# Padded row layout for the V and X tiles that feed the pair products

A Trainium2 kernel in raw Bass, reviewed for correctness before it was run.

## The reference

~~~python
import numpy as np
import jax
import jax.numpy as jnp
def _softmax(x, axis=-1):
    return jax.nn.softmax(x, axis=axis)
def _gelu(x):
    return jax.nn.gelu(x, approximate=True)
def _silu(x):
    return jax.nn.silu(x)
def _sigmoid(x):
    return jax.nn.sigmoid(x)
def _layernorm(x, axis=-1, eps=1e-05):
    m = jnp.mean(x, axis=axis, keepdims=True)
    v = jnp.var(x, axis=axis, keepdims=True)
    return (x - m) / jnp.sqrt(v + eps)
def _scatter_add(tgt, idx, src, axis=0):
    return tgt.at[idx].add(src)
def _segment_sum(src, seg, n):
    return jax.ops.segment_sum(src, seg, n)
kernel_name = 'mk_rec_standalone_d1_rec_r8_4e0ca1'
def setup_inputs(seed: int=0):
    np.random.seed(seed)
    _w = jnp.asarray
    def _rec_inputs():
        import jax
        import jax.numpy as jnp
        _rk = jax.random.key(seed)
        r_x = jnp.stack([jax.random.randint(jax.random.fold_in(jax.random.fold_in(_rk, 1), 0), (2048,), 72, 99964, jnp.int32), jax.random.randint(jax.random.fold_in(jax.random.fold_in(_rk, 1), 1), (2048,), 78, 99917, jnp.int32), jax.random.randint(jax.random.fold_in(jax.random.fold_in(_rk, 1), 2), (2048,), 131, 99898, jnp.int32), jax.random.randint(jax.random.fold_in(jax.random.fold_in(_rk, 1), 3), (2048,), 78, 99862, jnp.int32), jax.random.randint(jax.random.fold_in(jax.random.fold_in(_rk, 1), 4), (2048,), 17, 99945, jnp.int32), jax.random.randint(jax.random.fold_in(jax.random.fold_in(_rk, 1), 5), (2048,), 152, 99949, jnp.int32), jax.random.randint(jax.random.fold_in(jax.random.fold_in(_rk, 1), 6), (2048,), 81, 99775, jnp.int32), jax.random.randint(jax.random.fold_in(jax.random.fold_in(_rk, 1), 7), (2048,), 79, 99885, jnp.int32), jax.random.randint(jax.random.fold_in(jax.random.fold_in(_rk, 1), 8), (2048,), 71, 99987, jnp.int32), jax.random.randint(jax.random.fold_in(jax.random.fold_in(_rk, 1), 9), (2048,), 29, 99954, jnp.int32), jax.random.randint(jax.random.fold_in(jax.random.fold_in(_rk, 1), 10), (2048,), 28, 99945, jnp.int32), jax.random.randint(jax.random.fold_in(jax.random.fold_in(_rk, 1), 11), (2048,), 55, 99939, jnp.int32), jax.random.randint(jax.random.fold_in(jax.random.fold_in(_rk, 1), 12), (2048,), 18, 99907, jnp.int32), jax.random.randint(jax.random.fold_in(jax.random.fold_in(_rk, 1), 13), (2048,), 3, 99946, jnp.int32), jax.random.randint(jax.random.fold_in(jax.random.fold_in(_rk, 1), 14), (2048,), 6, 99946, jnp.int32), jax.random.randint(jax.random.fold_in(jax.random.fold_in(_rk, 1), 15), (2048,), 190, 99935, jnp.int32), jax.random.randint(jax.random.fold_in(jax.random.fold_in(_rk, 1), 16), (2048,), 96, 99865, jnp.int32), jax.random.randint(jax.random.fold_in(jax.random.fold_in(_rk, 1), 17), (2048,), 20, 99964, jnp.int32), jax.random.randint(jax.random.fold_in(jax.random.fold_in(_rk, 1), 18), (2048,), 45, 99917, jnp.int32), jax.random.randint(jax.random.fold_in(jax.random.fold_in(_rk, 1), 19), (2048,), 32, 99942, jnp.int32), jax.random.randint(jax.random.fold_in(jax.random.fold_in(_rk, 1), 20), (2048,), 1, 99938, jnp.int32), jax.random.randint(jax.random.fold_in(jax.random.fold_in(_rk, 1), 21), (2048,), 5, 99978, jnp.int32), jax.random.randint(jax.random.fold_in(jax.random.fold_in(_rk, 1), 22), (2048,), 1, 12483, jnp.int32), jax.random.randint(jax.random.fold_in(jax.random.fold_in(_rk, 1), 23), (2048,), 131, 99973, jnp.int32), jax.random.randint(jax.random.fold_in(jax.random.fold_in(_rk, 1), 24), (2048,), 46, 99986, jnp.int32), jax.random.randint(jax.random.fold_in(jax.random.fold_in(_rk, 1), 25), (2048,), 11, 12488, jnp.int32), jax.random.randint(jax.random.fold_in(jax.random.fold_in(_rk, 1), 26), (2048,), 22, 99973, jnp.int32), jax.random.randint(jax.random.fold_in(jax.random.fold_in(_rk, 1), 27), (2048,), 33, 99714, jnp.int32), jax.random.randint(jax.random.fold_in(jax.random.fold_in(_rk, 1), 28), (2048,), 39, 99987, jnp.int32), jax.random.randint(jax.random.fold_in(jax.random.fold_in(_rk, 1), 29), (2048,), 97, 99990, jnp.int32), jax.random.randint(jax.random.fold_in(jax.random.fold_in(_rk, 1), 30), (2048,), 15, 99971, jnp.int32), jax.random.randint(jax.random.fold_in(jax.random.fold_in(_rk, 1), 31), (2048,), 14, 99990, jnp.int32)], axis=0)
        return r_x
    r_x = _rec_inputs()
    def _L0_rec_setup():
        import jax, jax.numpy as jnp
        import numpy as np
        F = 32
        B = 256
        K = 64
        H = 64
        VOCAB = 12500
        key = jax.random.key(seed)
        ks = jax.random.split(key, 7)
        x = jax.random.randint(ks[0], (F, B), 0, VOCAB)
        emb_v = jax.random.normal(ks[1], (VOCAB, K), jnp.float32) * 0.05
        at_w = jax.random.normal(ks[2], (K, H), jnp.float32) * 0.1
        at_b = jnp.zeros((H,), jnp.float32)
        at_h = jax.random.normal(ks[3], (H, 1), jnp.float32) * 0.1
        p = jax.random.normal(ks[4], (K, 1), jnp.float32) * 0.1
        w0 = jnp.zeros((), jnp.float32)
        w1 = jax.random.normal(ks[5], (VOCAB, 1), jnp.float32) * 0.05
        return {'x': x, 'emb_v': emb_v, 'at_w': at_w, 'at_b': at_b, 'at_h': at_h, 'p': p, 'w0': w0, 'w1': w1}
    _L0_rec_all = _L0_rec_setup()
    _L0_rec_in = {k: v for k, v in _L0_rec_all.items() if k in ('emb_v', 'at_w', 'at_b', 'at_h', 'p', 'w0', 'w1')}
    del _L0_rec_all
    return {'r_x': r_x, 'L0_rec_emb_v': _L0_rec_in['emb_v'], 'L0_rec_at_w': _L0_rec_in['at_w'], 'L0_rec_at_b': _L0_rec_in['at_b'], 'L0_rec_at_h': _L0_rec_in['at_h'], 'L0_rec_p': _L0_rec_in['p'], 'L0_rec_w0': _L0_rec_in['w0'], 'L0_rec_w1': _L0_rec_in['w1']}
def reference(r_x, L0_rec_emb_v, L0_rec_at_w, L0_rec_at_b, L0_rec_at_h, L0_rec_p, L0_rec_w0, L0_rec_w1):
    import jax
    import jax.numpy as jnp
    def _L0_rec_ref(x, emb_v, at_w, at_b, at_h, p, w0, w1):
        import jax, jax.numpy as jnp
        import numpy as np
        F = 32
        B = 256
        K = 64
        H = 64
        VOCAB = 12500
        V = emb_v[x]
        iu, ju = np.triu_indices(F, k=1)
        VV = V[iu] * V[ju]
        hid = jax.nn.relu(jnp.einsum('pbk,kh->pbh', VV, at_w) + at_b)
        score = jnp.einsum('pbh,ho->pbo', hid, at_h)
        pooled = jnp.sum(VV * score, axis=0)
        at_fm_score = pooled @ p
        fm1 = w0 + jnp.sum(w1[x], axis=0)
        logit = at_fm_score + fm1
        prob = jax.nn.sigmoid(logit)
        return prob
    y = _L0_rec_ref(r_x, L0_rec_emb_v, L0_rec_at_w, L0_rec_at_b, L0_rec_at_h, L0_rec_p, L0_rec_w0, L0_rec_w1)
    return y
_drawn_inputs = setup_inputs
def setup_inputs(seed=0):
    import zlib
    import numpy as np
    out = dict(_drawn_inputs(seed))
    spreads = {'L0_rec_at_b': (0.0, 0.8)}
    factors = {'L0_rec_emb_v': 5.784,
     'L0_rec_at_w': 8.0,
     'L0_rec_at_h': 8.0,
     'L0_rec_p': 7.795,
     'L0_rec_w1': 7.883}
    for name, (base, spread) in spreads.items():
        noise = np.random.default_rng([zlib.crc32(name.encode()), seed]).standard_normal(out[name].shape)
        drawn = base * np.exp(spread * noise) if base else spread * noise
        out[name] = jnp.asarray(drawn.astype(out[name].dtype))
    for name, factor in factors.items():
        out[name] = (out[name] * factor).astype(out[name].dtype)
    return out
~~~

## The kernel before

This version read memory that it had not written, or went out of bounds:

~~~text
RuntimeError: Attempt to read data for sbuf tensor V0 (id: 37) accessed memory that's partially uninitialized
~~~

~~~python
import itertools
from contextlib import ExitStack
import concourse.bass as bass
from concourse import mybir
FIELDS, BATCH, EMB, HID, VOCAB = 32, 2048, 64, 64, 12500
QUARTERS = 4
NB = BATCH // QUARTERS
NM = NB // QUARTERS
FILL_M = 4
FILLS = NM // FILL_M
GROUP = FILL_M * QUARTERS
TILES = 2 * FILL_M
GATHERS = 2 * TILES
STEPS = FIELDS // 4
ROUNDS = 2 * STEPS
PAIRS = FIELDS - 1
COLS = GROUP * PAIRS
BANK = GROUP * FIELDS
ORDER = [(s, g) for s in range(STEPS) for g in range(2)]
FIRST_ORDER = [(s, g) for g in range(2) for s in range(STEPS // 2)] + ORDER[ROUNDS // 2:]
TURN_BEFORE, LATE_TURN = 6, 12
LATE_FILLS = (1, 2)
LOOP_BEFORE = 2
SCORED_AFTER = {5: (-1, (6, 7)), 11: (0, (0, 1, 2)), 15: (0, (3, 4, 5))}
LAST_STEPS = (6, 7)
X_SLOTS, H_SLOTS, Z_SLOTS = 4, 8, 3
RAW_SLOT = 4
HALF_FIELDS = FIELDS // 2
ROW = EMB + 1
EMB_AT, W1_AT = (1, 0), (0, EMB)
JOINT = EMB + 2
RUN = VOCAB // 128 // 4 * 4
PIECES = 4
PIECE = RUN // PIECES
MAIN = 128 * RUN
TAIL_RUN = 4
PLAIN_FILLS = 1
TAIL = (VOCAB - MAIN) // TAIL_RUN
GROUP_AFTER = (0, 3, 7, 10)
LANES, IN_FLIGHT, HELD_FILLS = 4, 3, 4
def segments(s):
    low = 2 * s
    return [(low, low + 1, low + 1, PAIRS - low), (HALF_FIELDS + low, HALF_FIELDS - 1, 0, low + 1)]
def run_of(tile, offset, dims):
    flat = tile[:, :]
    return bass.AP(flat.tensor, offset, [list(flat.ap[0])] + dims)
def turn_before(t):
    return LATE_TURN if isinstance(t, int) and t in LATE_FILLS else TURN_BEFORE
def z_slot(t, r):
    return (r if r < turn_before(t) else r + 1) % Z_SLOTS
TURN_SLOT = TURN_BEFORE % Z_SLOTS
def z_before(t, r):
    if r == 2:
        return -3
    if r < 2:
        return r - 2
    return r - 2 if turn_before(t) <= r < turn_before(t) + 2 else r - 3
def afm_kernel(nc, r_x, emb_v, at_w, at_b, at_h, p, w0, w1, out):
    fp32, bf16 = mybir.dt.float32, mybir.dt.bfloat16
    int32, uint32 = mybir.dt.int32, mybir.dt.uint32
    ALU = mybir.AluOpType
    ACT = mybir.ActivationFunctionType
    AX = mybir.AxisListType
    table = nc.dram_tensor("table", (VOCAB, JOINT), fp32, kind="Internal").ap()
    ctx = ExitStack()
    with ctx:
        def sb(name, shape, dt=fp32):
            return ctx.enter_context(nc.sbuf_tensor(name, shape, dt))
        def ps(name, shape):
            return ctx.enter_context(nc.psum_tensor(name, shape, fp32))
        def sem(name):
            return ctx.enter_context(nc.semaphore(name))
        w_sb = sb("w_sb", [128, HID])
        bias = sb("bias", [128, 1])
        hcol = sb("hcol", [128, 1])
        pcol = sb("pcol", [128, 1])
        pmask = sb("pmask", [128, 2])
        w0_sb = sb("w0_sb", [QUARTERS, 1])
        ident = sb("ident", [128, 128])
        score_w = sb("score_w", [128, STEPS, FIELDS])
        zeros = sb("zeros", [128, BANK], bf16)
        upper = sb("upper", [128, FIELDS])
        jrow_i = sb("jrow_i", [128, FIELDS], int32)
        prow_i = sb("prow_i", [128, 1], int32)
        step_i = sb("step_i", [128, STEPS, FIELDS // STEPS, STEPS], int32)
        own_step = sb("own_step", [128, STEPS, FIELDS])
        bits_i = sb("bits_i", [128, 4], int32)
        row_i = sb("row_i", [128, 1])
        row_q = sb("row_q", [128, 1])
        first_half = sb("first_half", [128, 1])
        upper_first = sb("upper_first", [128, FIELDS])
        lower_last = sb("lower_last", [128, HALF_FIELDS])
        pick_Q = sb("pick_Q", [128, QUARTERS])
        pick = sb("pick", [128, 2 * QUARTERS - 1])
        idx_raw = sb("idx_raw", [128, NB], int32)
        idx = sb("idx", [128, NB], uint32)
        joint_idx = sb("joint_idx", [128, NB], uint32)
        raw_w1 = sb("raw_w1", [128, RUN])
        joined = sb("joined", [128, RUN, JOINT])
        tail = sb("tail", [TAIL, TAIL_RUN, JOINT])
        tail_w1 = sb("tail_w1", [TAIL, TAIL_RUN])
        rows = [sb(f"rows{i}", [128, TILES, 2, ROW]) for i in range(2)]
        V_tile = [sb(f"V{i}", [128, 2 * BANK + 1]) for i in range(2)]
        V = [v[:, 0:2 * BANK].rearrange("p (b f) -> p b f", f=FIELDS) for v in V_tile]
        pV = sb("pV", [128, 2 * GROUP, 2, 2, FIELDS // 2])
        X_tile = sb("X", [128, X_SLOTS * 4 * BANK + 1])
        X = X_tile[:, 0:X_SLOTS * 4 * BANK].rearrange("p (s c b j) -> p s c b j", s=X_SLOTS, c=2, j=FIELDS)
        H = sb("H", [128, H_SLOTS, 2, 2 * COLS])
        raw = H[:, RAW_SLOT:H_SLOTS, :, :].rearrange("p s h c -> p (s h c)")[:, 0:RUN * EMB].rearrange("p (r e) -> p r e", e=EMB)
        gram = [sb(f"gram{i}", [128, GROUP, FIELDS]) for i in range(2)]
        gram_last = sb("gram_last", [128, GROUP, HALF_FIELDS])
        prod = sb("prod", [128, GROUP, FIELDS])
        idx_wrap, idx_sum = [z[:, :, :].rearrange("p b j -> p (b j)") for z in (gram[0], prod)]
        part = sb("part", [128, FILLS * GROUP])
        w1_all = sb("w1_all", [128, QUARTERS, NM])
        y_sb = sb("y_sb", [QUARTERS, QUARTERS, NM])
        warm = sb("warm", [QUARTERS, 1])
        Z = ps("Z", [128, Z_SLOTS, 2, BANK])
        SG = [ps(f"SG{i}", [128, GROUP, FIELDS]) for i in range(2)]
        logit = Z[0:QUARTERS, 0:2, :, 0:NM].rearrange("a s h m -> a (s h) m")
        idx_loaded = sem("idx_loaded")
        idx_chain = sem("idx_chain")
        idx_ready = sem("idx_ready")
        w1_loaded = sem("w1_loaded")
        raw_loaded = [sem(f"raw_loaded{k}") for k in range(PIECES)]
        rows_joined = [sem(f"rows_joined{k}") for k in range(PIECES)]
        tail_loaded = sem("tail_loaded")
        w1_joined = sem("w1_joined")
        table_stored = sem("table_stored")
        w_loaded = sem("w_loaded")
        h_loaded = sem("h_loaded")
        p_loaded = sem("p_loaded")
        bias_loaded = sem("bias_loaded")
        w0_loaded = sem("w0_loaded")
        zeros_ready = sem("zeros_ready")
        iotas_ready = sem("iotas_ready")
        mask_chain = sem("mask_chain")
        consts_ready = sem("consts_ready")
        pmask_ready = sem("pmask_ready")
        score_w_cleared = sem("score_w_cleared")
        ident_cleared = sem("ident_cleared")
        ident_ready = sem("ident_ready")
        w1_first = sem("w1_first")
        rows_landed = [sem(f"rows_landed{lane}") for lane in range(LANES)]
        first_turned = sem("first_turned")
        first_v = sem("first_v")
        rows_gathered = [sem(f"rows_gathered{i}") for i in range(2)]
        rows_turned = sem("rows_turned")
        w1_kept = sem("w1_kept")
        v_ready = sem("v_ready")
        pv_ready = sem("pv_ready")
        x_ready = sem("x_ready")
        z_ready = sem("z_ready")
        hid_ready = sem("hid_ready")
        scored = sem("scored")
        gram_ready = sem("gram_ready")
        gram_halves = sem("gram_halves")
        gram_masked = sem("gram_masked")
        prod_ready = sem("prod_ready")
        part_ready = sem("part_ready")
        sigmoid_loaded = sem("sigmoid_loaded")
        logit_ready = sem("logit_ready")
        y_ready = sem("y_ready")
        y_stored = sem("y_stored")
        block = ctx.enter_context(nc.Block())
        def over_fills(eng, fill):
            fill(0, 0, True, False)
            fill(1, 1, False, False)
            fill(2, 0, False, False)
            with eng.Fori(3, FILLS - 2, 2) as t:
                fill(t, 1, False, False)
                fill(t + 1, 0, False, False)
            fill(FILLS - 1, (FILLS - 1) % 2, False, True)
        def gathered(t, parity):
            return 16 * GATHERS // 2 * (t - parity - HELD_FILLS + 2)
        def landed(gathers):
            return 16 * gathers // LANES
        def piece(dram, k):
            return dram[0:MAIN, :].rearrange("(p r) k -> p r k", p=128)[:, k * PIECE:(k + 1) * PIECE, :]
        def last_rows(dram):
            return dram[MAIN:VOCAB, :].rearrange("(p r) k -> p r k", r=TAIL_RUN)
        def load_idx(eng, q):
            eng.dma_start(idx_raw[q * FIELDS:(q + 1) * FIELDS, :], r_x[:, q * NB:(q + 1) * NB]).then_inc(idx_loaded, 16)
        def load_piece(eng, k):
            eng.dma_start(raw[:, k * PIECE:(k + 1) * PIECE, :], piece(emb_v, k)).then_inc(raw_loaded[k], 16)
        def store_piece(eng, k):
            eng.dma_start(piece(table, k), joined[:, k * PIECE:(k + 1) * PIECE, :]).then_inc(table_stored, 16)
        @block.sync
        def _(sp):
            for q in range(QUARTERS // 2):
                load_idx(sp, q)
            for k in range(PIECES):
                load_piece(sp, k)
            sp.dma_start(tail[:, :, 1:1 + EMB], last_rows(emb_v)).then_inc(tail_loaded, 16)
            sp.wait_ge(w1_joined, 4)
            for k in range(PIECES):
                sp.wait_ge(rows_joined[k], 1)
                store_piece(sp, k)
            sp.wait_ge(tail_loaded, 16)
            sp.dma_start(last_rows(table), tail[:, :, :]).then_inc(table_stored, 16)
            sp.wait_ge(y_ready, 1)
            sp.dma_start(out.rearrange("(q a m) o -> a q (m o)", q=QUARTERS, a=QUARTERS), y_sb[:, :, :]).then_inc(y_stored, 16)
            sp.wait_ge(y_stored, 16)
        @block.gpsimd
        def _(pool):
            nc.gpsimd.iota(prow_i[:, :], pattern=[[0, 1]], base=0, channel_multiplier=1)
            nc.gpsimd.iota(step_i[:, :, :, :], pattern=[[1, STEPS], [0, FIELDS // STEPS], [-1, STEPS]], base=0,
                           channel_multiplier=0)
            nc.gpsimd.iota(jrow_i[:, :], pattern=[[1, FIELDS]], base=0, channel_multiplier=0).then_inc(iotas_ready, 1)
            nc.gpsimd.memset(ident[:, :], 0.0).then_inc(ident_cleared, 1)
            pool.wait_ge(ident_cleared, 1)
            nc.gpsimd.affine_select(out=ident[:, :], in_=ident[:, :], compare_op=ALU.not_equal, fill=1.0, base=0,
                                    pattern=[[-1, 128]], channel_multiplier=1).then_inc(ident_ready, 1)
            flat = table.rearrange("v (k o) -> (v k) o", o=1)
            def gather(t, paced=False):
                joint, held = t >= PLAIN_FILLS, t < HELD_FILLS
                source, at_rows = (flat, joint_idx) if joint else (emb_v, idx)
                for g in range(2):
                    for m in range(FILL_M):
                        if paced and g == 0 and m == 0:
                            pool.wait_ge(gram_ready, t - 1)
                        elif paced and m % 2 == 0:
                            pool.wait_ge(z_ready, ROUNDS * (t - 2) + GROUP_AFTER[2 * g + m // 2])
                        for half in range(2):
                            n = GATHERS * t + 2 * (FILL_M * g + m) + half
                            if held and n >= IN_FLIGHT:
                                pool.wait_ge(rows_landed[(n - IN_FLIGHT) % LANES], 16 * ((n - IN_FLIGHT) // LANES + 1))
                            col = (2 * half + g) * NM + t * FILL_M + m
                            c0, c1 = (0, ROW) if joint else (EMB_AT[half], EMB_AT[half] + EMB)
                            arrived = rows_landed[n % LANES] if held else rows_gathered[t % 2]
                            pool.indirect_dma_start(out=rows[t % 2][:, g * FILL_M + m, half, c0:c1], out_offset=None,
                                                    in_=source,
                                                    in_offset=bass.IndirectOffsetOnAxis(ap=at_rows[:, col:col + 1], axis=0)
                                                    ).then_inc(arrived, 16)
            plain_w1 = [(Q, n) for n in range(PLAIN_FILLS * FILL_M) for Q in range(QUARTERS)]
            def gather_w1(Q, n):
                at = bass.IndirectOffsetOnAxis(ap=idx[:, Q * NM + n:Q * NM + n + 1], axis=0)
                pool.indirect_dma_start(out=w1_all[:, Q, n:n + 1], out_offset=None, in_=w1, in_offset=at
                                        ).then_inc(w1_first, 16)
            pool.wait_ge(idx_ready, 1)
            gather(0)
            pool.wait_ge(idx_ready, 4)
            pool.wait_ge(table_stored, 16 * (PIECES + 1))
            gather(1)
            pool.wait_ge(first_turned, 2)
            gather(2)
            for t in range(3, FILLS):
                pool.wait_ge(rows_turned, t - 2)
                pool.wait_ge(w1_kept, 2 * (t - 1 - PLAIN_FILLS))
                gather(t, paced=True)
            for Q, n in plain_w1:
                gather_w1(Q, n)
        @block.vector
        def _(dve):
            nc.vector.memset(zeros[:, :], 0.0).then_inc(zeros_ready, 1)
            for tile in V_tile:
                nc.vector.memset(tile[:, 2 * BANK:2 * BANK + 1], 0.0)
            dve.wait_ge(idx_loaded, 16 * QUARTERS)
            for k, (m0, m1) in enumerate(((0, FILL_M), (FILL_M, NM))):
                raws, wrap, total, ok = [z[:, :].rearrange("p (a m) -> p a m", a=QUARTERS)[:, :, m0:m1]
                                         for z in (idx_raw, idx_wrap, idx_sum, idx)]
                nc.vector.tensor_scalar(wrap, raws, 0.0, float(VOCAB), ALU.is_lt, ALU.mult).then_inc(idx_chain, 1)
                dve.wait_ge(idx_chain, 2 * k + 1)
                nc.vector.tensor_tensor(total, raws, wrap, ALU.add).then_inc(idx_chain, 1)
                dve.wait_ge(idx_chain, 2 * k + 2)
                nc.vector.tensor_scalar(ok, total, 0.0, float(VOCAB - 1), ALU.max, ALU.min).then_inc(idx_ready, 1)
            dve.wait_ge(idx_ready, 2)
            for half in range(2):
                cols = slice(half * 2 * NM, (half + 1) * 2 * NM)
                nc.vector.tensor_scalar(joint_idx[:, cols], idx[:, cols], float(JOINT), float(half), ALU.mult, ALU.add
                                        ).then_inc(idx_ready, 1)
            dve.wait_ge(w1_loaded, 32)
            for c in (0, 1 + EMB):
                nc.vector.tensor_copy(joined[:, :, c], raw_w1[:, :]).then_inc(w1_joined, 1)
                nc.vector.tensor_copy(tail[:, :, c], tail_w1[:, :]).then_inc(w1_joined, 1)
            for k in range(PIECES):
                dve.wait_ge(raw_loaded[k], 16)
                r0, r1 = k * PIECE, (k + 1) * PIECE
                nc.vector.tensor_copy(joined[:, r0:r1, 1:1 + EMB], raw[:, r0:r1, :]).then_inc(rows_joined[k], 1)
            nc.vector.memset(score_w[:, :, :], 0.0).then_inc(score_w_cleared, 1)
            nc.vector.memset(pick[:, :], 0.0).then_inc(mask_chain, 1)
            dve.wait_ge(iotas_ready, 1)
            dve.wait_ge(mask_chain, 1)
            nc.vector.memset(pick[:, QUARTERS - 1:QUARTERS], 1.0)
            nc.vector.tensor_scalar(bits_i[:, 0:1], prow_i[:, :], 15, 1, ALU.bitwise_and, ALU.logical_shift_left)
            nc.vector.tensor_scalar(bits_i[:, 1:2], prow_i[:, :], 4, 1, ALU.logical_shift_right, ALU.bitwise_and)
            nc.vector.tensor_scalar(bits_i[:, 2:3], prow_i[:, :], 4, 2, ALU.logical_shift_right, ALU.bitwise_and)
            nc.vector.tensor_scalar(bits_i[:, 3:4], prow_i[:, :], 6, None, ALU.logical_shift_right).then_inc(mask_chain, 1)
            dve.wait_ge(mask_chain, 2)
            nc.vector.tensor_tensor(row_i[:, :], bits_i[:, 0:1], bits_i[:, 1:2], ALU.add)
            nc.vector.tensor_tensor(row_q[:, :], bits_i[:, 2:3], bits_i[:, 3:4], ALU.add).then_inc(mask_chain, 1)
            dve.wait_ge(mask_chain, 3)
            nc.vector.tensor_scalar(upper[:, :], jrow_i[:, :], row_i[:, :], None, ALU.is_gt)
            nc.vector.tensor_scalar(first_half[:, :], row_i[:, :], float(HALF_FIELDS), None, ALU.is_lt)
            nc.vector.tensor_scalar(lower_last[:, :], jrow_i[:, HALF_FIELDS:FIELDS], row_i[:, :], None, ALU.is_lt)
            nc.vector.tensor_scalar(own_step[:, :, :], step_i[:, :, :, :].rearrange("p s a e -> p s (a e)"), 0.0, None,
                                    ALU.is_equal)
            nc.vector.tensor_scalar(pick_Q[:, :], jrow_i[:, 0:QUARTERS], row_q[:, :], None, ALU.is_equal).then_inc(mask_chain, 1)
            nc.vector.memset(pmask[:, :], 0.0).then_inc(mask_chain, 1)
            dve.wait_ge(mask_chain, 4)
            nc.vector.tensor_scalar(upper_first[:, :], upper[:, :], first_half[:, :], None, ALU.mult).then_inc(mask_chain, 1)
            dve.wait_ge(mask_chain, 6)
            dve.wait_ge(p_loaded, 32)
            for half in range(2):
                rng = slice(64 * half, 64 * half + 64)
                last = nc.vector.tensor_copy(pmask[rng, half:half + 1], pcol[rng, :])
            last.then_inc(pmask_ready, 1)
            dve.wait_ge(score_w_cleared, 1)
            dve.wait_ge(h_loaded, 32)
            for half in range(2):
                rng = slice(64 * half, 64 * half + 64)
                own = slice(HALF_FIELDS * half, HALF_FIELDS * half + HALF_FIELDS)
                last = nc.vector.tensor_scalar(score_w[rng, :, own], own_step[rng, :, own], hcol[rng, 0:1], None, ALU.mult)
            last.then_inc(consts_ready, 1)
            def mask_gram(t, parity):
                dve.wait_ge(gram_ready, t + 1)
                last = HALF_FIELDS - 1
                nc.vector.tensor_tensor(gram_last[:, :, 0:last], SG[parity][:, :, HALF_FIELDS:FIELDS - 1],
                                        lower_last[:, 0:last].unsqueeze(1).to_broadcast([128, GROUP, last]), ALU.mult)
                nc.vector.tensor_tensor(gram[parity][:, :, 0:PAIRS], SG[parity][:, :, 1:FIELDS],
                                        upper_first[:, 1:FIELDS].unsqueeze(1).to_broadcast([128, GROUP, PAIRS]), ALU.mult
                                        ).then_inc(gram_halves, 1)
                dve.wait_ge(gram_halves, t + 1)
                nc.vector.tensor_tensor(gram[parity][:, :, 0:last], gram[parity][:, :, 0:last],
                                        gram_last[:, :, 0:last], ALU.add).then_inc(gram_masked, 1)
            def weigh(t, parity):
                dve.wait_ge(gram_masked, t + 1)
                dve.wait_ge(scored, STEPS * (t + 1))
                nc.vector.tensor_tensor(prod[:, :, 0:PAIRS], SG[parity][:, :, 0:PAIRS], gram[parity][:, :, 0:PAIRS],
                                        ALU.mult).then_inc(prod_ready, 1)
            def sum_pairs(t):
                dve.wait_ge(prod_ready, t + 1)
                nc.vector.tensor_reduce(part[:, bass.ds(t * GROUP, GROUP)], prod[:, :, 0:PAIRS], AX.X, ALU.add
                                        ).then_inc(part_ready, 1)
            def products(t, parity, first, last):
                if not first:
                    dve.wait_ge(v_ready, t)
                for r, (s, g) in enumerate(FIRST_ORDER if first else ORDER):
                    if first and r in (0, STEPS // 2):
                        dve.wait_ge(first_v, g + 1)
                    if r == 8:
                        mask_gram(t, parity)
                    if r == 10 and not first:
                        weigh(t - 1, 1 - parity)
                    if r == 12 and not first:
                        sum_pairs(t - 1)
                    if not first:
                        dve.wait_ge(z_ready, ROUNDS * t + r - 2 * X_SLOTS + 1)
                    elif s >= X_SLOTS:
                        dve.wait_ge(z_ready, FIRST_ORDER.index((s - X_SLOTS, g)) + 1)
                    x0, v0 = (4 * (s % X_SLOTS) + g) * BANK, g * BANK
                    for i, j, at, n in segments(s):
                        vj = run_of(V_tile[parity], v0 + j, [[1, 2], [FIELDS, GROUP], [1, n]])
                        vi = run_of(V_tile[parity], v0 + i, [[1, 2], [FIELDS, GROUP], [0, n]])
                        xo = run_of(X_tile, x0 + at, [[2 * BANK + 1, 2], [FIELDS, GROUP], [1, n]])
                        last_one = nc.vector.tensor_tensor(xo, vj, vi, ALU.mult)
                    last_one.then_inc(x_ready, 1)
            over_fills(dve, products)
            weigh(FILLS - 1, (FILLS - 1) % 2)
            sum_pairs(FILLS - 1)
        @block.scalar
        def _(act):
            def keep_v(t, parity):
                act.wait_ge(rows_turned, t)
                if not (isinstance(t, int) and t == 1):
                    act.wait_ge(x_ready, ROUNDS * (t - 1))
                    act.wait_ge(gram_ready, t - 1)
                nc.scalar.copy(V[parity][:, :, :], Z[:, TURN_SLOT, :, :].rearrange("p g (b f) -> p (g b) f", f=FIELDS)
                               ).then_inc(v_ready, 1)
            def keep_pv(t, parity, half):
                if isinstance(t, int) and t == 0:
                    act.wait_ge(first_v, 2)
                    act.wait_ge(pmask_ready, 1)
                else:
                    act.wait_ge(v_ready, t)
                    act.wait_ge(gram_ready, t)
                nc.scalar.activation(pV[:, :, half, :, :], V[parity][:, :, :].rearrange("p b (i c) -> p b c i", c=2),
                                     ACT.Copy, scale=pmask[:, half:half + 1]).then_inc(pv_ready, 1)
            def keep_w1(t, parity):
                for half in range(2):
                    src = rows[parity][:, :, half, W1_AT[half]].rearrange("p (g m) -> p g m", g=2)
                    nc.scalar.copy(w1_all[:, 2 * half:2 * half + 2, bass.ds(t * FILL_M, FILL_M)], src
                                   ).then_inc(w1_kept, 1)
            for q in range(QUARTERS // 2, QUARTERS):
                load_idx(nc.scalar, q)
            nc.scalar.dma_start(raw_w1[:, :], w1[0:MAIN, :].rearrange("(p r) o -> p (r o)", p=128)).then_inc(w1_loaded, 16)
            for half in range(2):
                lo, hi = half * 64, half * 64 + 64
                nc.scalar.dma_start(w_sb[lo:hi, :], at_w).then_inc(w_loaded, 16)
            for half in range(2):
                lo, hi = half * 64, half * 64 + 64
                nc.scalar.dma_start(bias[lo:hi, :], at_b.rearrange("(h o) -> h o", o=1)).then_inc(bias_loaded, 16)
                nc.scalar.dma_start(pcol[lo:hi, :], p).then_inc(p_loaded, 16)
                nc.scalar.dma_start(hcol[lo:hi, :], at_h).then_inc(h_loaded, 16)
            nc.scalar.dma_start(tail_w1[:, :], w1[MAIN:VOCAB, :].rearrange("(p r) o -> p (r o)", r=TAIL_RUN)).then_inc(w1_loaded, 16)
            nc.scalar.dma_start(w0_sb[:, :], w0.to_broadcast([QUARTERS, 1])).then_inc(w0_loaded, 16)
            act.wait_ge(ident_ready, 1)
            nc.scalar.activation(warm[:, :], ident[0:QUARTERS, 0:1], ACT.Sigmoid).then_inc(sigmoid_loaded, 1)
            def first_keep_v(g):
                act.wait_ge(first_turned, g + 1)
                nc.scalar.copy(V[0][:, g * GROUP:(g + 1) * GROUP, :], SG[1][:, :, :]).then_inc(first_v, 1)
            first_keep_v(0)
            act.wait_ge(bias_loaded, 32)
            def relus(t, parity, first, last):
                for r in range(ROUNDS):
                    if not last and not first:
                        late = turn_before(t) == LATE_TURN
                        if r == turn_before(t):
                            keep_v(t + 1, 1 - parity)
                        if r == (14 if late else 12):
                            keep_pv(t + 1, 1 - parity, 0)
                            keep_w1(t + 1, 1 - parity)
                        if r == (15 if late else 14):
                            keep_pv(t + 1, 1 - parity, 1)
                    if first and r == STEPS // 2:
                        first_keep_v(1)
                        for half in range(2):
                            keep_pv(0, 0, half)
                    act.wait_ge(z_ready, ROUNDS * t + r + 1)
                    s, g = (FIRST_ORDER if first else ORDER)[r]
                    if g == 0 and (not first or s >= H_SLOTS):
                        act.wait_ge(scored, STEPS * t + s - H_SLOTS + 1)
                    nc.scalar.activation(H[:, s % H_SLOTS, :, COLS * g:COLS * g + COLS], Z[:, z_slot(t, r), :, 0:COLS], ACT.Relu,
                                         bias=bias[:, 0:1]).then_inc(hid_ready, 1)
                if first:
                    keep_v(1, 1)
                    for half in range(2):
                        keep_pv(1, 1, half)
                    keep_w1(1, 1)
            over_fills(act, relus)
            act.wait_ge(w0_loaded, 16)
            act.wait_ge(logit_ready, 1)
            nc.scalar.activation(y_sb[:, :, :], logit,
                                 ACT.Sigmoid, bias=w0_sb[:, 0:1]).then_inc(y_ready, 1)
        @block.tensor
        def _(pe):
            def turn(t, parity):
                if isinstance(t, int) and t < HELD_FILLS:
                    for lane in range(LANES):
                        pe.wait_ge(rows_landed[lane], landed(GATHERS * (t + 1)))
                    pe.nop(nofuse=True)
                else:
                    pe.wait_ge(rows_gathered[parity], gathered(t, parity))
                embs = rows[parity][:, :, :, :].rearrange("p t h k -> p t (h k)")
                for g in range(2):
                    for m in range(FILL_M):
                        last = nc.tensor.transpose(Z[:, TURN_SLOT, g, 128 * m:128 * m + 128],
                                                   embs[:, g * FILL_M + m, 1:1 + 2 * EMB], ident[:, :])
                last.then_inc(rows_turned, 1)
            def first_turn(g):
                for lane in range(LANES):
                    pe.wait_ge(rows_landed[lane], landed(GATHERS // 2 * (g + 1)))
                pe.nop(nofuse=True)
                if g == 1:
                    pe.wait_ge(first_v, 1)
                embs = rows[0][:, :, :, :].rearrange("p t h k -> p t (h k)")
                banked = SG[1][:, :, :].rearrange("p b f -> p (b f)")
                for m in range(FILL_M):
                    last = nc.tensor.transpose(banked[:, 128 * m:128 * m + 128],
                                               embs[:, g * FILL_M + m, 1:1 + 2 * EMB], ident[:, :])
                last.then_inc(first_turned, 1)
            def keep_busy(n):
                for _ in range(n):
                    nc.tensor.matmul(SG[0][0:32, :, :], zeros[:, 0:32], zeros[:, :].rearrange("p (b j) -> p b j", j=FIELDS),
                                     start=True, stop=True)
            def hidden(t, r, first, last):
                pe.wait_ge(x_ready, ROUNDS * t + r + 1)
                if r == turn_before(t) + 2 and not first and not last:
                    pe.wait_ge(v_ready, t + 1)
                elif not first or r >= Z_SLOTS:
                    pe.wait_ge(hid_ready, ROUNDS * t + z_before(t, r) + 1)
                pe.nop(nofuse=True)
                s, g = (FIRST_ORDER if first else ORDER)[r]
                for half in range(2):
                    k = slice(64 * half, 64 * half + 64)
                    for par in range(2):
                        done = nc.tensor.matmul(Z[64 * par:64 * par + 64, z_slot(t, r), half, 0:COLS], w_sb[k, :],
                                                X[k, s % X_SLOTS, par, GROUP * g:GROUP * g + GROUP, 1:FIELDS],
                                                start=True, stop=True)
                done.then_inc(z_ready, 1)
            def scores(t, parity, s):
                order = FIRST_ORDER if isinstance(t, int) and t == 0 else ORDER
                pe.wait_ge(hid_ready, ROUNDS * t + order.index((s, 1)) + 1)
                if s == 0:
                    if isinstance(t, int) and t == 0:
                        pe.wait_ge(consts_ready, 1)
                    pe.wait_ge(gram_masked, t + 1)
                for g in range(2):
                    for half in range(2):
                        at = 32 * (2 * g + half)
                        hid = H[:, s % H_SLOTS, half, g * COLS:(g + 1) * COLS]
                        last = nc.tensor.matmul(SG[parity][at:at + 32, :, 0:PAIRS], score_w[:, s, :],
                                                hid.rearrange("p (b j) -> p b j", j=PAIRS),
                                                start=(s == 0), stop=(s == STEPS - 1), skip_group_check=True)
                last.then_inc(scored, 1)
            def grams(t, parity):
                pe.wait_ge(pv_ready, 2 * t + 2)
                if not (isinstance(t, int) and t <= 1):
                    pe.wait_ge(prod_ready, t - 1)
                for b in range(GROUP):
                    for g in range(2):
                        for half in range(2):
                            at = 32 * (2 * g + half)
                            last = nc.tensor.matmul(SG[parity][at:at + 32, b, :],
                                                    pV[:, g * GROUP + b, half, :, :].rearrange("p c i -> p (c i)"),
                                                    V[parity][:, g * GROUP + b, :], start=(b == 0), stop=(b == GROUP - 1),
                                                    skip_group_check=True)
                last.then_inc(gram_ready, 1)
            pe.wait_ge(ident_ready, 1)
            first_turn(0)
            pe.wait_ge(zeros_ready, 1)
            keep_busy(6)
            pe.wait_ge(w_loaded, 32)
            def products(t, parity, first, last, rounds=range(ROUNDS)):
                for r in rounds:
                    if r == turn_before(t) and not first and not last:
                        pe.wait_ge(hid_ready, ROUNDS * t + turn_before(t) - Z_SLOTS + 1)
                        turn(t + 1, 1 - parity)
                    hidden(t, r, first, last)
                    if first and r == 3:
                        first_turn(1)
                    if first and r == 5:
                        grams(0, 0)
                    if first and r == ROUNDS - 1:
                        pe.wait_ge(hid_ready, ROUNDS - 1)
                        turn(1, 1)
                    if r in SCORED_AFTER:
                        back, steps = SCORED_AFTER[r]
                        for s in steps:
                            if back == 0:
                                scores(t, parity, s)
                            elif not first:
                                scores(t - 1, 1 - parity, s)
                    if r == ROUNDS - 1 and not last:
                        grams(t + 1, 1 - parity)
            def linear_term():
                pe.wait_ge(w1_first, 16 * QUARTERS * PLAIN_FILLS * FILL_M)
                pe.wait_ge(w1_kept, 2 * (FILLS - PLAIN_FILLS))
                pe.wait_ge(hid_ready, ROUNDS * FILLS)
                for Q in range(QUARTERS):
                    for q in range(QUARTERS):
                        rng = slice(32 * q, 32 * q + 32)
                        nc.tensor.matmul(logit[:, q, :], pick[rng, QUARTERS - 1 - Q:2 * QUARTERS - 1 - Q],
                                         w1_all[rng, Q, :], start=(Q == 0), stop=False,
                                         tile_position=(32 * q, 0), skip_group_check=True)
            head, rest = range(LOOP_BEFORE), range(LOOP_BEFORE, ROUNDS)
            products(0, 0, True, False)
            products(1, 1, False, False)
            products(2, 0, False, False)
            products(3, 1, False, False, head)
            with pe.Fori(3, FILLS - 2, 2) as t:
                products(t, 1, False, False, rest)
                products(t + 1, 0, False, False)
                products(t + 2, 1, False, False, head)
            products(FILLS - 1, (FILLS - 1) % 2, False, True, rest)
            for s in LAST_STEPS:
                scores(FILLS - 1, (FILLS - 1) % 2, s)
            linear_term()
            by_q = part[:, :].rearrange("p (m q) -> p q m", q=QUARTERS)
            for done, m0, m1 in ((FILLS - 1, 0, NM - FILL_M), (FILLS, NM - FILL_M, NM)):
                pe.wait_ge(part_ready, done)
                for q in range(QUARTERS):
                    last = nc.tensor.matmul(logit[:, q, m0:m1], pick_Q[:, :], by_q[:, q, m0:m1],
                                            start=False, stop=True, skip_group_check=True)
            last.then_inc(logit_ready, 1)
_INS = ["r_x", "L0_rec_emb_v", "L0_rec_at_w", "L0_rec_at_b", "L0_rec_at_h", "L0_rec_p", "L0_rec_w0", "L0_rec_w1"]
def kernel(**inputs):
    import numpy as _np
    import concourse.bacc as _bacc
    from concourse import mybir as _mybir
    from concourse.bass_utils import run_bass_kernel_spmd as _run
    nc = _bacc.Bacc("TRN2", target_bir_lowering=False, num_devices=1)
    arrays, args = {}, []
    for name in _INS:
        a = _np.ascontiguousarray(inputs[name])
        if a.ndim == 0:
            a = a.reshape(1, 1)
        arrays[f"in_{name}_dram"] = a
        args.append(nc.dram_tensor(f"in_{name}_dram", a.shape, _mybir.dt.from_np(a.dtype), kind="ExternalInput").ap())
    out = nc.dram_tensor("out_dram", (BATCH, 1), _mybir.dt.float32, kind="ExternalOutput").ap()
    afm_kernel(nc, *args, out)
    r = _run(nc, [arrays], core_ids=[0])
    return r.results[0]["out_dram"]
~~~

## The change

Each sample's row in `V_tile` grows from 32 to 33 elements and gets its own zeroed pad column. Each row of `X` also grows to 33. One vector instruction can then form the products of two neighbouring fields, the second shifted by one element, without running into the next sample's row. The access patterns in `products`, the views used by the copies and matmuls, and the start-up memset all follow the new strides.

~~~diff
--- before.py
+++ after.py
@@ -15,8 +15,9 @@
 ROUNDS = 2 * STEPS
 PAIRS = FIELDS - 1
 COLS = GROUP * PAIRS
 BANK = GROUP * FIELDS
+V_ROW, X_ROW = FIELDS + 1, PAIRS + 2
 ORDER = [(s, g) for s in range(STEPS) for g in range(2)]
 FIRST_ORDER = [(s, g) for g in range(2) for s in range(STEPS // 2)] + ORDER[ROUNDS // 2:]
 TURN_BEFORE, LATE_TURN = 6, 12
 LATE_FILLS = (1, 2)
@@ -41,10 +42,9 @@
 def segments(s):
     low = 2 * s
     return [(low, low + 1, low + 1, PAIRS - low), (HALF_FIELDS + low, HALF_FIELDS - 1, 0, low + 1)]
 def run_of(tile, offset, dims):
-    flat = tile[:, :]
-    return bass.AP(flat.tensor, offset, [list(flat.ap[0])] + dims)
+    return bass.AP(tile.tensor, offset, [list(tile.ap[0])] + dims)
 def turn_before(t):
     return LATE_TURN if isinstance(t, int) and t in LATE_FILLS else TURN_BEFORE
 def z_slot(t, r):
     return (r if r < turn_before(t) else r + 1) % Z_SLOTS
@@ -99,13 +99,12 @@
         joined = sb("joined", [128, RUN, JOINT])
         tail = sb("tail", [TAIL, TAIL_RUN, JOINT])
         tail_w1 = sb("tail_w1", [TAIL, TAIL_RUN])
         rows = [sb(f"rows{i}", [128, TILES, 2, ROW]) for i in range(2)]
-        V_tile = [sb(f"V{i}", [128, 2 * BANK + 1]) for i in range(2)]
-        V = [v[:, 0:2 * BANK].rearrange("p (b f) -> p b f", f=FIELDS) for v in V_tile]
+        V_tile = [sb(f"V{i}", [128, 2 * GROUP, V_ROW]) for i in range(2)]
+        V = [v[:, :, 0:FIELDS] for v in V_tile]
         pV = sb("pV", [128, 2 * GROUP, 2, 2, FIELDS // 2])
-        X_tile = sb("X", [128, X_SLOTS * 4 * BANK + 1])
-        X = X_tile[:, 0:X_SLOTS * 4 * BANK].rearrange("p (s c b j) -> p s c b j", s=X_SLOTS, c=2, j=FIELDS)
+        X = sb("X", [128, X_SLOTS, 2, 2 * GROUP, X_ROW])
         H = sb("H", [128, H_SLOTS, 2, 2 * COLS])
         raw = H[:, RAW_SLOT:H_SLOTS, :, :].rearrange("p s h c -> p (s h c)")[:, 0:RUN * EMB].rearrange("p (r e) -> p r e", e=EMB)
         gram = [sb(f"gram{i}", [128, GROUP, FIELDS]) for i in range(2)]
         gram_last = sb("gram_last", [128, GROUP, HALF_FIELDS])
@@ -253,9 +252,9 @@
         @block.vector
         def _(dve):
             nc.vector.memset(zeros[:, :], 0.0).then_inc(zeros_ready, 1)
             for tile in V_tile:
-                nc.vector.memset(tile[:, 2 * BANK:2 * BANK + 1], 0.0)
+                nc.vector.memset(tile[:, :, FIELDS:V_ROW], 0.0)
             dve.wait_ge(idx_loaded, 16 * QUARTERS)
             for k, (m0, m1) in enumerate(((0, FILL_M), (FILL_M, NM))):
                 raws, wrap, total, ok = [z[:, :].rearrange("p (a m) -> p a m", a=QUARTERS)[:, :, m0:m1]
                                          for z in (idx_raw, idx_wrap, idx_sum, idx)]
@@ -347,13 +346,13 @@
                     if not first:
                         dve.wait_ge(z_ready, ROUNDS * t + r - 2 * X_SLOTS + 1)
                     elif s >= X_SLOTS:
                         dve.wait_ge(z_ready, FIRST_ORDER.index((s - X_SLOTS, g)) + 1)
-                    x0, v0 = (4 * (s % X_SLOTS) + g) * BANK, g * BANK
+                    x0, v0 = (4 * (s % X_SLOTS) + g) * GROUP * X_ROW, g * GROUP * V_ROW
                     for i, j, at, n in segments(s):
-                        vj = run_of(V_tile[parity], v0 + j, [[1, 2], [FIELDS, GROUP], [1, n]])
-                        vi = run_of(V_tile[parity], v0 + i, [[1, 2], [FIELDS, GROUP], [0, n]])
-                        xo = run_of(X_tile, x0 + at, [[2 * BANK + 1, 2], [FIELDS, GROUP], [1, n]])
+                        vj = run_of(V_tile[parity][:, :, :], v0 + j, [[1, 2], [V_ROW, GROUP], [1, n]])
+                        vi = run_of(V_tile[parity][:, :, :], v0 + i, [[1, 2], [V_ROW, GROUP], [0, n]])
+                        xo = run_of(X[:, :, :, :, :], x0 + at, [[2 * GROUP * X_ROW + 1, 2], [X_ROW, GROUP], [1, n]])
                         last_one = nc.vector.tensor_tensor(xo, vj, vi, ALU.mult)
                     last_one.then_inc(x_ready, 1)
             over_fills(dve, products)
             weigh(FILLS - 1, (FILLS - 1) % 2)
~~~

## The check

The check is the build for the chip, then a run in the instruction-level simulator with its race detector on. The run must end, and the outputs must be finite and agree with the reference within bounds. The ways it can end:

A. it passes
B. a data race: two accesses to the same memory (SBUF, PSUM or DRAM) that nothing orders, a PSUM bank conflict among them
C. a semaphore race: a wait that different increments can meet, or an increment or clear that is not ordered with a wait and can change what the wait sees
D. deadlock or hang: instructions wait on each other for ever, whether the build finds the cycle, the simulator stops, or the run times out
E. NaN or inf turns up in an output or on the way
F. wrong values: finite, but they differ from the reference by more than the check allows
G. a read of memory that was never written or still holds another tile's data, or an access out of bounds
H. the build refuses the kernel: no space, an operand or instruction that the hardware rules do not allow, or a check of the builder such as low-precision accumulation
I. the chip stops the program with an error

## The review, before the run

**Pair-product addresses (the changed code).** `GROUP`=16 and `V_ROW`=`X_ROW`=33. In the first segment, `low=2s` and `n=31-low`.
- For c=0 it reads V columns low+1..31 and writes X columns low+1..31.
- For c=1 it reads low+2..32 and writes low+2..32. Column 32 is the row's own pad.

The second segment reads V columns 15..15+low (c=0) or 16..16+low (c=1). It writes X columns 0..low or 1..low+1. The largest `vi` column is 17+14=31.

PE reads `X[..., 1:FIELDS]`, columns 1..31. These are fully written for both c, and the two segments never overlap.

**Bounds.** The V maximum is 528+495+32=1055 of 1056 elements. The X maximum is 13·528+1057+495+31=8447 of 8448. The slot stride 4·16·33 equals 2·32·33, and the c stride 2·16·33 plus the shift of 1 matches the tensor.

**Uninitialised reads.** `memset(tile[:, :, FIELDS:V_ROW], 0.0)` covers every pad of both V tiles. In fill 0 the group-0 products end at element 527. Group 1 starts at 528, so DVE no longer touches bytes that `first_keep_v(1)` has yet to write. Later DVE increments that DVE itself waits on (`idx_chain`) order the memset before the products. ACT's V writes also follow it, through `idx_ready`, the gathers and `first_turned`.

**Other users of V and X.** The ACT copies, the `"p b (i c) -> p b c i"` split and the gram operand all tolerate a row stride of 33. No `X_tile` reference remains. SBUF use is about 170 KiB per partition, below the roughly 208 KiB usable according to the Trainium skill's SBUF page.

**Column meaning.** Upper rows put field j at X column j, hence score column j-1, which matches `SG[:, :, 1:FIELDS]`. Rows from 16 on use column j-15, hence score j-16, which matches `gram_last`. The masks drop the remaining columns.

**V reuse.** `keep_v(t)` waits `x_ready` 16(t-1) and `gram_ready` t-1, so all readers of fill t-2 are finished. `products(t)` waits `v_ready` t.

**X reuse.** The wait `ROUNDS * t + r - 2 * X_SLOTS + 1` covers round r-8, the same slot and group. Fill 0 uses `FIRST_ORDER.index`, and its last eight rounds agree with `ORDER`, so fill 1 is right too. DVE writing one group while PE reads the other interleaves by stride, but the bytes are disjoint.

**Z banks.** The turn takes slot 0. Rounds tb and tb+1 wait for r-2, and round tb+2 waits `v_ready`. Across fills, rounds 0, 1, 2 reuse the slots of rounds 14, 15, 13, matching -2, -1, -3. In fill 1, round 0 overwrites the turned rows only after `x_ready` 17, which needs `v_ready` 1.

**SG banks.** `grams(t+1)` waits `prod_ready` t, and `scores` at s=0 waits `gram_masked`. Z uses six banks and SG two, eight in total.

**H and pV.** `scored` 8t+s-7 protects the same H slot of the previous fill. `keep_pv` waits `gram_ready`.

**Gathers.** Four lanes with three in flight never mix two increments on one lane. `gathered(4,0)`=256=16·16. `w1_kept` ends at 62=2·31. The table is read only after `table_stored` 80.

**Deadlock.** In fill 0, ACT round 4 needs `first_turn(1)`, which PE issues after round 3. `grams(0,0)` after round 5 needs `pv_ready` 2, which ACT gives at round 4. DVE round 8 then gets `gram_ready` 1. Late fills turn at 12 and feed `pv_ready` by ACT round 15. No cycle was found.

**Numerics.** Everything substantive is fp32. The pad product is 0·V and is never read.

**Least trusted place.** The steady-state handshakes after the first product deserve the least trust, because the earlier run stopped before exercising them. The strided overlap of X writes with PE reads of the other group matters most there. An unordered pair with the same interleaving, the `tail` DMA and the `tail[:, :, c]` copies, precedes the old stopping point.

A 0.82, B 0.05, C 0.02, D 0.02, E 0.01, F 0.03, G 0.03, H 0.02, I 0.00

Forecast: A

## The result

The version passed the check. It also gave the right result on a Trainium2 chip.

## Why

The earlier run stopped on an uninitialised read of `V0`. The message does not name the instruction, but the old strides leave one candidate element.

In the first segment the second half (c=1) reads columns low+2..32. With rows of 32 elements, column 32 is column 0 of the next sample. For the last sample of group 0 that is element 15·32+32 = 512, the first element of group 1.

In fill 0, `FIRST_ORDER` runs four group-0 rounds after `dve.wait_ge(first_v, g + 1)` with g=0. ACT reaches `first_keep_v(1)` only after its wait for `z_ready` 4, which needs those four rounds, so by the code element 512 was still unwritten when they read it. The old single zero cell at 1024 protected only the end of group 1.

**V now.** Each row has 33 elements, so column 32 is the sample's own pad. Group 0 ends at 495+32 = 527 and group 1 starts at 528.

The pads are written by `nc.vector.memset(tile[:, :, FIELDS:V_ROW], 0.0)` on the engine that reads them. DVE then waits on `idx_chain` increments from its own later instructions, long before the first product. ACT writes only columns 0..31 through `V = [v[:, :, 0:FIELDS] for v in V_tile]`, so it never touches a pad.

Two slips would each have broken V (neither was run):
- Keeping the memset at the last element only would leave the other pads unwritten.
- Leaving `[FIELDS, GROUP]` as the stride in `vj` or `vi` would read the wrong fields.

Zeroing element 512 in the old layout is not a slip of this kind: the four rounds that read it are ordered before ACT's write of it by the same `z_ready` wait. It was not run either.

**X.** PE reads `1:FIELDS`. For c=0 the segments write low+1..31 and 0..low; for c=1 they write low+2..32 and 1..low+1. Columns 1..31 are therefore always covered.

The c step `2 * GROUP * X_ROW + 1` is the c stride of 1056 plus the shift of one. The highest element is 6864+1057+495+31 = 8447 of 8448.

In the old X, column 32 fell on column 0 of a neighbouring row (for the last row of the tensor, on the spare element), which PE never reads. X left unpadded was not run.

**X reuse.** In fill 0, round 8 is (4,0) and waits for `z_ready` 1; round 9 is (4,1) and waits for 5. Both are the rounds that read the same slot and group under `FIRST_ORDER`. Later fills wait for 16t+r-7, meaning round r-8 has finished. A count one too low here would let DVE overwrite X while PE still reads it.

**V reuse.** `keep_v` waits for `x_ready` at 16(t-1) and `gram_ready` at t-1. These cover DVE's and PE's reads of the fill two earlier. The reads in `keep_pv` are earlier on ACT itself, and that fill's grams wait for them through `pv_ready`.

**Turned rows in Z.** Slot 0 holds fill 1's turned rows after fill 0. PE's `turn(1, 1)` waits for `hid_ready` 15, so round 14's use of that slot is over. Round 0 of fill 1 needs `x_ready` 17, and DVE gives that only after `v_ready` 1. ACT has then copied the slot.

**What the runs settle.** The only difference between the two versions is the layout of V and X and the code that addresses it. The first stopped on V0; the second passed with the race detector on and was right on the chip. The later handshakes are unchanged, and the passing run exercised them.

Not settled: which instruction raised the old error, whether V alone would have been enough, and what the strides of 33 cost in time.

## On a chip

A simulator pass leaves open the chip's real timing. The check does count a PSUM bank conflict as a data race; the Trainium skill's PSUM page says that two engines meeting in one bank and quadrant raise an error and can corrupt data without stalling. Here the version was also right on a Trainium2 chip, as the result states; how many runs that covers is not shown.

## The review in hindsight

The forecast of A was right. The deciding step was under "Uninitialised reads": "In fill 0 the group-0 products end at element 527. Group 1 starts at 528, so DVE no longer touches bytes that `first_keep_v(1)` has yet to write." It was backed by the memset over every pad and by bounds of 1055 of 1056 and 8447 of 8448.

One gap is real. The review never worked out the old address, element 512, that explains the earlier error. Doing so would have shown that the cure addresses the cause and not merely a nearby read.

The place named as least trusted, the handshakes after the first product, held.

## What to carry to other kernels

When one instruction covers two shifted rows, work out the last element of the last row in each group, not only the end of the tensor. If it falls in a neighbour's row, ask whether another engine has written that row yet, and which wait orders that write with the read. When padding cures this, check that every pad is written and ordered before its first read, that every hand-built stride uses the new row length, and that the largest offset stays inside the tensor.
